# A change to a kernel

A Trainium2 kernel in raw Bass. Each change is traced through the code before it is run; then its result is given, and at the end why.

## The inputs

From the reference program:

~~~python
kernel_name = 'mk_lm_tower_d1_tok_ids256_r4_a0cb89'
~~~

The reference program's inputs, by name, type and shape:

~~~text
x: int32 [8, 512]
L0_tok_emb: float32 [64, 128]
L0_tok_W_upd: float32 [128, 128]
L0_tok_b_upd: float32 [128]
L0_tok_W_f: float32 [128, 128]
L0_tok_b_f: float32 [128]
L0_tok_decay_param: float32 [1]
L0_tok_norm_g: float32 [128]
L0_tok_norm_b: float32 [128]
L0_tok_cms_ln_g: float32 [4, 128]
L0_tok_cms_ln_b: float32 [4, 128]
L0_tok_cms_W1: float32 [4, 128, 512]
L0_tok_cms_b1: float32 [4, 512]
L0_tok_cms_W2: float32 [4, 512, 128]
L0_tok_cms_b2: float32 [4, 128]
L0_tok_head_W: float32 [128, 64]
L0_tok_head_b: float32 [64]
L0_attn_t: float32 [4]
L0_attn_w_qkv: float32 [64, 384]
L0_attn_mem_kv: float32 [2, 4, 32, 4]
L0_attn_w_out: float32 [128, 64]
L0_attn_b_out: float32 [64]
L0_attn_g_out: float32 [64]
L0_attn_g_pre: float32 [64]
L0_ffn_gamma: float32 [64]
L0_ffn_beta: float32 [64]
L0_ffn_Wr: float32 [64, 8]
L0_ffn_br: float32 [8]
L0_ffn_W1: float32 [8, 64, 128]
L0_ffn_b1: float32 [8, 128]
L0_ffn_W2: float32 [8, 128, 64]
L0_ffn_b2: float32 [8, 64]
~~~

## The kernel

This version passes the check below. Parts that the changes do not touch are left out, as marked.

~~~python
import concourse.bass as bass
from concourse import mybir
from contextlib import ExitStack
fp32 = mybir.dt.float32
fp32r = mybir.dt.float32r
i32 = mybir.dt.int32
u32 = mybir.dt.uint32
ALU = mybir.AluOpType
ACT = mybir.ActivationFunctionType
AX = mybir.AxisListType
P = 128
B, S, V = 8, 512, 64
NT = S // P
D, L = 128, 4
F = 4 * D // P
D2 = 64
HEADS, DH, NMEM = 4, 32, 4
E = 8
# ... lines 19 to 21 left out
LEAD = 6
REPEATS = 3
# ... lines 24 to 26 left out
HEAD_BANK = (7, 6)
# ... lines 28 to 39 left out
C_MK = 43
NCOL = 47
R_HEADB, R_BOUT, R_GOUT, R_BR, R_DECAY = 0, 64, 128, 192, 200
NROW = 201
K_ID, K_CEN, K_BLK, K_II, K_BACK8, K_VOC, K_SEL, K_HALF = 0, 128, 256, 384, 448, 456, 457, 465
# ... lines 45 to 50 stand in the diff
    return 2 * j + 5 if j < 3 else B + j
def q_bank(b):
    return 6 if b < 7 else 1
def product_bank(b):
    return 7 if b < 7 else 5
# ... lines 56 to 60 left out
    return 1 if b else 2
GROUPS = ((0, 4), (4, 2), (6, 2))
GROUP_OF = (0, 0, 0, 0, 1, 1, 2, 2)
def spread_bank(n):
# ... lines 65 to 72 stand in the diff
    def __init__(self, engine, semaphore):
        self.engine, self.semaphore, self.n = engine, semaphore, 0
    def inc(self, instruction):
        instruction.then_inc(self.semaphore, 1)
# ... lines 77 to 80 left out
def build(nc, tok_in, emb_in, wupd_in, wf_in, w1_in, w2_in, headw_in, cols_in, rows_in, cons_in,
          wqkv_in, wout_in, memv_in, wr_in, ew1_in, ew2_in, eb2_in, out_hbm):
    ctx = ExitStack()
    with ctx:
        def sb(name, shape, dt=fp32):
            return ctx.enter_context(nc.sbuf_tensor(name, shape, dt))
        def sem(name):
            return ctx.enter_context(nc.semaphore(name))
        x = sb("x", [P, B, S])
        w_all = sb("w_all", [P, L, 2, F, 2, P])
        hid = sb("hid", [P, 2, F, S])
        hid_hi = sb("hid_hi", [P, 2, F, S], fp32r)
        hid_lo = sb("hid_lo", [P, 2, F, S], fp32r)
        xn = sb("xn", [P, 2, S])
        xn_hi = sb("xn_hi", [P, 2, S], fp32r)
        xn_lo = sb("xn_lo", [P, 2, S], fp32r)
# ... lines 97 to 109 left out
        scratch = sb("scratch", [P, 8, S])
        rstd_row = sb("rstd_row", [P, 4, S])
# ... lines 112 to 134 left out
        ew1_raw = sb("ew1_raw", [P, E * P])
        ew1 = sb("ew1", [P, 2, E * P], fp32r)
        ew2_raw = sb("ew2_raw", [P, E, D2])
        ew2 = sb("ew2", [P, E, 2, D2], fp32r)
# ... lines 139 to 144 stand in the diff
        eb2_mix = sb("eb2_mix", [4 * E, D2])
        eb2 = sb("eb2", [P, P], fp32r)
        sel = sb("sel", [P, E], fp32r)
        br_fold = sb("br_fold", [P, E])
# ... lines 149 to 156 left out
        qT = sb("qT", [P, 2, S])
# ... lines 158 to 166 left out
        KEXP = S + NMEM
# ... lines 168 to 187 left out
        zst1 = two_rows(ew1_raw[:, :], 0, S)
# ... lines 189 to 197 left out
        z_all = hid_hi[:, :, :, :].rearrange("p a f s -> p (a f s)")
        wT_all = hid_lo[:, :, :, :].rearrange("p a f s -> p (a f s)")
        NHG, NSLOT = 8, 6
        hw_hi = weights_space[:, 5120:5120 + NSLOT * S].bitcast(fp32r)
# ... lines 202 to 204 left out
        def hw(s):
            return hid[:, 1, s, :] if s < 4 else x[:, s - 4, :]
        def hw_lo(s):
            if s < 4:
                return (xn_hi, xn_lo)[s // 2][:, s % 2, :]
            return weights_space[:, 4096 + (s - 4) * S:4096 + (s - 3) * S].bitcast(fp32r)
        ps = ctx.enter_context(nc.psum_tensor("ps", [P, 8, 512], fp32))
        bank = [ps[:, n, :] for n in range(8)]
        YB, TB, BB = 4, 6, 7
        def parts_of_row(b):
            return (slice(0, S),) if b < B - 1 else (slice(0, S // 2), slice(S // 2, S))
        def sum_bank(b, k):
            return bank[6 + b % 2] if b < B - 1 else bank[6 * k]
        ld = {n: sem("ld_" + n) for n in
              ("cons", "cols", "rows", "emb", "wupd", "wf", "w1", "w2", "headw", "wqkv", "wout",
               "memv", "wr", "ew1", "ew2", "eb2")}
# ... lines 221 to 225 left out
        tmem_done = sem("tmem_done")
        tanh_done = sem("tanh_done")
        tables_ready = sem("tables_ready")
        w1_scaled, w1_centred = sem("w1_scaled"), sem("w1_centred")
# ... lines 230 to 235 stand in the diff
        onehot_dve, onehot_pool = sem("onehot_dve"), sem("onehot_pool")
        decay_done, looked_up = sem("decay_done"), sem("looked_up")
        decay_copied, scanned, pre_ready = sem("decay_copied"), sem("scanned"), sem("pre_ready")
        x_t, stats_ready, rstd_ready = sem("x_transposed"), sem("stats_ready"), sem("rstd_ready")
# ... lines 240 to 251 left out
        kmax_ready, kexp_ready, v_ready = sem("kmax_ready"), sem("kexp_ready"), sem("v_ready")
        qsub_ready, qexp_ready, qn_ready = sem("qsub_ready"), sem("qexp_ready"), sem("qn_ready")
        k_t, kt_ready, q_t, qt_ready = sem("k_t"), sem("kt_ready"), sem("q_t"), sem("qt_ready")
        ctx_done, ctm_ready, m_done, m_ready = (sem("ctx_done"), sem("ctm_ready"), sem("m_done"),
                                                sem("m_ready"))
# ... lines 257 to 266 left out
        hw_ready, hwhi_act = sem("hw_ready"), sem("hwhi_act")
        hwlo_dve, hwlo_pool = sem("hwlo_dve"), sem("hwlo_pool")
        e2_done, y_done, y_copied = sem("e2_done"), sem("y_done"), sem("y_copied")
# ... lines 270 to 282 left out
        def _(sp):
            def load(name, dst, src):
                sp.dma_start(dst, src).then_inc(ld[name], 16)
            def load_tokens(c):
                piece = slice(c * (B * S // TOKC), (c + 1) * (B * S // TOKC))
# ... lines 288 to 307 left out
            load("ew1", ew1_raw[:, :], ew1_in)
            load("ew2", ew2_raw[:, :, :].rearrange("p e n -> p (e n)"), ew2_in)
            load("eb2", eb2_raw[:, :], eb2_in)
            for j in range(SPREAD_BY_PE, L * B):
                slot = j % 4
# ... lines 313 to 315 left out
                sp.dma_start(roots_hbm[slot].rearrange("(p t) -> p t", t=NT), rstd[:, slot, :]).then_inc(rstd_stored, 16)
                sp.wait_ge(rstd_stored, (j - SPREAD_BY_PE + 1) * 16)
                sp.wait_ge(normed, B + j - 3 + FREE)
                sp.dma_start(rstd_row[:, slot, :], roots_hbm[slot].partition_broadcast(P)).then_inc(rstd_loaded, 16)
            for b in range(B):
                dst = out_hbm[b, :, :].rearrange("(t p) c -> p t c", p=P)
                for k, part in enumerate(parts_of_row(b)):
# ... lines 323 to 328 left out
        def _(pool):
# ... lines 330 to 355 left out
            def inverse_root_of_row(n, slot):
                pool.wait_ge(stats_ready, n + 1 + FREE)
                st, vi = stats6[:, slot, :, :], var_in[:, slot, :, :]
# ... lines 359 to 368 left out
                pool.tensor_tensor(rstd[:, slot, :], vi[:, 0, :], two[:, 0:NT], ALU.mult).then_inc(rstd_ready, 1)
            def one_hot(n):
                pool.wait_ge(ld_tok[n], 16)
                pool.tensor_scalar(onehot[:, n * S:(n + 1) * S], toks[:, n * S:(n + 1) * S], vocab_id, None,
                                   ALU.is_equal).then_inc(onehot_pool, 1)
            pool.wait_ge(ld["cons"], 16)
# ... lines 375 to 381 left out
            pool.wait_ge(ld["w2"], 16)
# ... lines 383 to 414 left out
            def output_norm(b, k):
                pool.wait_ge(osum_ready, b + 1)
                v = own.inc(pool.tensor_scalar(e2o[:, k, :], osum[:, k, :], 1.0 / D2, 1e-24 / D2, ALU.mult, ALU.max))
                own.wait(v)
                pool.tensor_tensor(r2[:, k, :], e2o[:, k, :], mhalf[:, 0:NT], ALU.pow).then_inc(r2_ready, 1)
            def expert_norm(b, k):
                pool.wait_ge(mv1_ready, b + 1)
                mv, vi = mv1[:, k, :, :], h1v[:, k, :, :]
                v = own.inc(pool.tensor_scalar(vi[:, 0, :], mv[:, :, 1], 1.0 + EPS, EPS * EPS, ALU.mult, ALU.add))
                own.inc(pool.tensor_scalar(vi[:, 1, :], mv[:, :, 0], -1.0, None, ALU.mult))
                own.wait(v)
# ... lines 426 to 431 stand in the diff
                if b:
                    residual_base(b - 1)
            for m in range(FIRST_LAP, 0):
                a, e, f = m + 9, m + 6, m + 5
# ... lines 436 to 439 left out
                if e >= 0:
                    output_norm(e, e % 2)
                if a + 3 < B:
                    roots_of(a + 3)
                if a + 2 < B:
# ... lines 445 to 465 stand in the diff
            act.preload_act_table(ACT.Gelu)
            act.wait_ge(ld["rows"], 16)
            act.activation(small[:, 0:1], rows[:, R_DECAY:R_DECAY + 1], ACT.Tanh, scale=0.5).then_inc(tanh_done, 1)
            def decays(n):
# ... lines 470 to 489 left out
            act.wait_ge(ld["cols"], 16)
            decays(0)
            for n in range(B):
                if n + 1 < B:
                    decays(n + 1)
                if n == 3:
                    act.wait_ge(ld["w1"], 16)
                    w1_in(0)
                    w1_in(1)
                if n == 4:
                    act.wait_ge(ld["w2"], 16)
# ... lines 501 to 525 left out
            def projection_scale():
                for n in ("wqkv", "wr"):
                    act.wait_ge(ld[n], 16)
# ... lines 529 to 536 left out
            def expert_scale(h):
                if h == 0:
                    act.wait_ge(ld["ew1"], 16)
                act.activation(halves(ew1_g, h), halves(ew1_raw, h), ACT.Copy,
                               scale=cols[:, C_GAMMA:C_GAMMA + 1]).then_inc(late_scaled, 1)
            def first_layer_hi(h):
                act.wait_ge(late_scaled, 3 + h)
                act.activation(halves(ew1[:, 0, :], h), halves(ew1_g, h), ACT.Copy).then_inc(late_hi_ready, 1)
            def second_layer_hi():
                act.wait_ge(ld["ew2"], 16)
                act.activation(ew2[:, :, 0, :], ew2_raw[:, :, :], ACT.Copy).then_inc(late_hi_ready, 1)
            def expert_bias_hi():
                act.wait_ge(ld["eb2"], 16)
# ... lines 550 to 588 left out
            def exp_k(b, k):
                act.wait_ge(kmax_ready, b + 1)
                act.activation(kexp[:, k, 0:S], bank[4 * k + 1], ACT.Exp, bias=kstat[:, k, 1:2],
                               accum_out=kstat[:, k, 2:3])
                act.activation(kexp[:, k, S:S + NMEM], cols[:, C_MK:C_MK + NMEM], ACT.Exp,
# ... lines 594 to 607 left out
            def output_squares(b, k):
                act.wait_ge(o_done, b + 1)
                act.activation(tiles(osq[:, k, :]), o_view(b)[:, 0, :, :], ACT.Square).then_inc(osq_ready, 1)
            def ez_of(b, k):
                act.wait_ge(s1_ready, b + 1)
                if b >= 2:
                    act.wait_ge(ezlo_ready, b - 1)
                for t in range(NT):
                    tile = slice(t * D2, (t + 1) * D2)
                    last = act.activation(ezf[:, k, tile], h1[:, b, :][:, tile], ACT.Identity,
                                          bias=s1_shift[:, k, t:t + 1], scale=s1[:, k, t:t + 1])
                last.then_inc(ez_ready, 1)
# ... lines 620 to 623 left out
            def expert_z_turned(b):
                act.wait_ge(ez_t, b + 1)
                act.activation(z_all[:, b * S:(b + 1) * S], bank[ez_bank(b)], ACT.Copy).then_inc(eza_ready, 1)
            def gate(p):
                r = group(p)
                act.wait_ge(gap_ready, p + 1)
                act.activation(top[:, 5, r], top[:, 4, r], ACT.Tanh, scale=0.5).then_inc(gate_tanh, 1)
            def copy_gates(b):
                act.wait_ge(gates_t, b + 1)
                act.activation(wT_all[:, b * S:(b + 1) * S], bank[gates_bank(b)], ACT.Copy,
                               scale=0.5).then_inc(gates_copied, 1)
            def copy_sum(b):
                act.wait_ge(y_done, b + 1)
                for part in parts_of_row(b):
# ... lines 638 to 643 stand in the diff
                slot = n % NSLOT
                act.wait_ge(hw_ready, n + 1)
                act.activation(hw_hi[:, slot * S:(slot + 1) * S], hw(slot), ACT.Copy).then_inc(hwhi_act, 1)
            z_turned(0, 0)
# ... lines 648 to 650 left out
            for m in range(FIRST_LAP, -1):
                a, c, d, e, f = m + 9, m + 8, m + 7, m + 6, m + 5
                if e >= 0:
                    output_squares(e, e % 2)
# ... lines 655 to 658 left out
                if f >= 0:
                    ez_of(f, f % 2)
# ... lines 661 to 663 left out
                    z_hi(a + 2, a % 2)
                if 0 < a and a + 1 < B:
                    z_turned(a + 1, (a + 1) % 2)
                copy_v(a, a % 2)
# ... lines 668 to 723 stand in the diff
            own = Own(dve, own_dve)
            for free in (stats_ready, normed, scanned, out_ready):
                dve.sem_inc(free, FREE)
            dve.wait_ge(embt_done, 1)
            dve.tensor_copy(embT, bank[6][:, 0:P]).then_inc(embt_copied, 1)
            dve.wait_ge(ld["cols"], 16)
# ... lines 730 to 735 left out
            dve.wait_ge(ld["cons"], 16)
# ... lines 737 to 744 left out
            dve.wait_ge(ld["emb"], 16)
# ... lines 746 to 759 left out
            def row_stats(slot, waited):
                dve.wait_ge(x_t, waited)
                for t in range(NT):
                    last = dve.bn_stats(stats6[:, slot, t, :], bank[TB][:, t * P:(t + 1) * P])
                last.then_inc(stats_ready, 1)
            def one_hot(n):
                dve.wait_ge(ld_tok[n], 16)
                dve.tensor_scalar(onehot[:, n * S:(n + 1) * S], toks[:, n * S:(n + 1) * S], vocab_id, None,
# ... lines 768 to 835 left out
            def output_weights():
                v = own.inc(dve.tensor_scalar(bout_share[:, 0:D2], rows[:, R_BOUT:R_BOUT + D2], 1.0 / HEADS, None, ALU.mult))
                dve.wait_ge(ld["wout"], 16)
# ... lines 839 to 847 left out
            def first_layer_lo(h):
                part = slice(h * (E * P // 2), (h + 1) * (E * P // 2))
                dve.wait_ge(late_hi_ready, 3 + h)
                dve.tensor_tensor(ew1[:, 1, part], ew1_g[:, part], ew1[:, 0, part].bitcast(fp32),
                                  ALU.subtract).then_inc(late_weights, 1)
            def second_layer_lo():
                dve.wait_ge(late_hi_ready, 5)
                dve.tensor_tensor(ew2[:, :, 1, :], ew2_raw[:, :, :], ew2[:, :, 0, :].bitcast(fp32),
                                  ALU.subtract).then_inc(late_weights, 1)
# ... lines 857 to 865 left out
            def expert_bias(v):
                own.wait(v)
                dve.tensor_tensor(eb2[0:4 * E, 0:D2], eb2_mix[:, :], eb2_hi[:, :].bitcast(fp32),
                                  ALU.add).then_inc(late_weights, 1)
            def row_moments(src, st, out):
# ... lines 871 to 873 left out
                for t in range(NT):
                    last = dve.bn_aggr(out[:, t, :], st[:, t, :])
                return last
# ... lines 877 to 982 left out
            def masked_context(b, k):
                dve.wait_ge(ctx_done, b + 1)
                dve.tensor_tensor(ctm[:, k, :], bank[4 * k + 1][:, P:2 * P], blkmask, ALU.mult).then_inc(ctm_ready, 1)
            def scaled_m(b, k, v):
                own.wait(v)
                dve.wait_ge(m_done, b + 1)
                dve.scalar_tensor_tensor(mx_sb[:, b % 4, :], bank[4 * k + 1][:, 2 * P:3 * P], kstat[:, k, 5:6],
                                         bout_share[:, :], ALU.mult, ALU.add).then_inc(m_ready, 1)
            def output_sums(b, k):
                dve.wait_ge(osq_ready, b + 1)
                dve.reduce_sum(osum[:, k, :], tiles(osq[:, k, :]), AX.X).then_inc(osum_ready, 1)
            def scaled_output(b, k):
                dve.wait_ge(r2_ready, b + 1)
                dve.wait_ge(res_ready, b + 1)
                for t in range(NT):
                    tile = slice(t * D2, (t + 1) * D2)
                    last = dve.scalar_tensor_tensor(h1[:, b, :][:, tile], o_view(b)[:, 1, t, :], r2[:, k, t:t + 1],
                                                    h0[:, b, :][:, tile], ALU.mult, ALU.add)
                last.then_inc(h1_ready, 1)
            def residual_moments(b, k):
                dve.wait_ge(h1_ready, b + 1)
                row_moments(tiles(h1[:, b, :]), st1[:, k, :, :], mv1[:, k, :, :]).then_inc(mv1_ready, 1)
            def expert_z_lo(b, k):
                dve.wait_ge(ezhi_ready, b + 1)
                st = tiles(zst1[:, k, :], 2 * D2)
                dve.tensor_tensor(st[:, :, D2:2 * D2].bitcast(fp32r), tiles(ezf[:, k, :]), st[:, :, 0:D2],
                                  ALU.subtract).then_inc(ezlo_ready, 1)
# ... lines 1010 to 1015 left out
            def take_logits(p):
                l = lg[:, group(p), :]
                dve.wait_ge(router_done, p + 1)
                parts = bank[logits_bank(p)][:, 0:group_size(p) * 2 * E].rearrange("p (r h e) -> p r h e", h=2, e=E)
                chain(dve.tensor_tensor(l, parts[:, :, 0, :], br_fold[:, :].unsqueeze(1).broadcast_to([P, group_size(p), E]),
                                        ALU.add))
                dve.tensor_tensor(l, parts[:, :, 1, :], l, ALU.add).then_inc(logits_taken, 1)
            def first_max(p):
                r = group(p)
                l, e1 = (a[:, r, :] for a in (lg, eq1))
                dve.wait_ge(logits_taken, p + 1)
                chain(dve.reduce_max(top[:, 0, r], l, AX.X))
                own.inc(dve.tensor_tensor(e1, l, each(top[:, 0, r], p), ALU.is_equal))
                return own.n
            def first_hot(p, v):
                r = group(p)
                e1, o1 = (a[:, r, :] for a in (eq1, oh1))
                own.wait(v)
                chain(dve.tensor_tensor(e1, e1, later(p), ALU.mult))
                chain(dve.reduce_max(top[:, 1, r], e1, AX.X))
                own.inc(dve.tensor_tensor(o1, e1, each(top[:, 1, r], p), ALU.is_equal))
                return own.n
            def second_max(p, v):
                r = group(p)
                l, o1, e2 = (a[:, r, :] for a in (lg, oh1, eq2))
                own.wait(v)
                chain(dve.scalar_tensor_tensor(l, o1, -3e38, l, ALU.mult, ALU.add))
                chain(dve.reduce_max(top[:, 2, r], l, AX.X))
                dve.tensor_tensor(top[:, 4, r], top[:, 0, r], top[:, 2, r], ALU.subtract).then_inc(gap_ready, 1)
                own.inc(dve.tensor_tensor(e2, l, each(top[:, 2, r], p), ALU.is_equal))
                return own.n
            def second_hot(p, v):
                r = group(p)
                e2, o2 = (a[:, r, :] for a in (eq2, oh2))
                own.wait(v)
                chain(dve.tensor_tensor(e2, e2, later(p), ALU.mult))
                chain(dve.reduce_max(top[:, 3, r], e2, AX.X))
                own.inc(dve.tensor_tensor(o2, e2, each(top[:, 3, r], p), ALU.is_equal))
                return own.n
            def weights(p, v):
                r = group(p)
                o1, o2, total, gap, w = (a[:, r, :] for a in (oh1, oh2, eq1, eq2, wgt))
                own.wait(v)
                own.inc(dve.tensor_tensor(total, o1, o2, ALU.add))
                chain(dve.tensor_tensor(gap, o1, o2, ALU.subtract))
                dve.wait_ge(gate_tanh, p + 1)
                chain(dve.tensor_tensor(w, gap, each(top[:, 5, r], p), ALU.mult))
                own.inc(dve.tensor_tensor(w, w, total, ALU.add))
                return own.n
            def gates_out(p, v):
                r = group(p)
                twice = wgt[:, r, :].unsqueeze(2).broadcast_to([P, group_size(p), 2, E])
                parts = w_pad[:, r, 0:4 * E].rearrange("p r (c n) -> p r c n", c=2)
                own.wait(v)
                chain(dve.tensor_copy(parts[:, :, :, 0:E].bitcast(fp32r), twice))
                dve.tensor_tensor(parts[:, :, :, E:2 * E].bitcast(fp32r), twice, parts[:, :, :, 0:E],
                                  ALU.subtract).then_inc(gates_ready, 1)
            def dve_job(n):
                slot = n % NSLOT
                dve.wait_ge(eg_done, n + 1)
                dve.wait_ge(wb_done, n + 1)
                dve.tensor_tensor(hw(slot), hg(n % NHG), bank[spread_bank(n)],
# ... lines 1078 to 1084 stand in the diff
                for k, part in enumerate(parts_of_row(b)):
                    t = slice(part.start // P, part.stop // P)
                    halves, row = tiles(sum_bank(b, k), P)[:, t, :], tiles(h1[:, b, :])[:, t, :]
                    dve.wait_ge(yt_done, b + k + 1)
                    v = own.inc(dve.tensor_tensor(row, halves[:, :, 0:D2], row, ALU.add))
# ... lines 1090 to 1092 left out
            for m in range(FIRST_LAP, -1):
# ... lines 1094 to 1096 left out
                if e >= 0:
                    output_sums(e, e % 2)
# ... lines 1099 to 1104 left out
                if c >= 0:
                    masked_context(c, c % 2)
                if f >= 0:
                    expert_z_lo(f, f % 2)
# ... lines 1109 to 1112 left out
                if e >= 0:
                    scaled_output(e, e % 2)
# ... lines 1115 to 1117 left out
                    scaled_m(c, c % 2, v_total[c])
                if e >= 0:
                    residual_moments(e, e % 2)
                if a == 1:
# ... lines 1122 to 1185 stand in the diff
        def _(pe):
            def mm(out, lhsT, rhs, start=True, stop=True):
                return pe.matmul(out, lhsT, rhs, start=start, stop=stop)
            pe.wait_ge(ld["cons"], 16)
            pe.wait_ge(ld["emb"], 16)
            pe.transpose(bank[6][:, 0:P], emb2, ident).then_inc(embt_done, 1)
            pe.wait_ge(ld["wupd"], 16)
            pe.wait_ge(embt_copied, 1)
            mm(bank[7][:, 0:P], wupd, embT).then_inc(u_done, 1)
            pe.wait_ge(ld["wf"], 16)
            pe.wait_ge(ld["cols"], 16)
            pe.wait_ge(u_ready, 2)
            mm(bank[4][:, 0:1], centre, cols[:, C_BF:C_BF + 1])
            mm(bank[5][:, 0:P], uT, wf).then_inc(tmem_done, 1)
            def turn(src, ready, count, n, every_fourth=False):
# ... lines 1201 to 1203 left out
                for t in range(NT):
                    part = fourths[:, t, :] if every_fourth else src[:, t * P:(t + 1) * P]
                    last = pe.transpose(bank[TB][:, t * P:(t + 1) * P], part, ident)
                last.then_inc(x_t, 1)
            def broadcast(slot, n):
                pe.wait_ge(rstd_ready, n + 1)
                pe.wait_ge(normed, n + FREE)
                for t in range(NT):
                    last = pe.transpose(bank[BB][:, t * P:(t + 1) * P], rstd[:, slot, t:t + 1].broadcast_to([P, P]), ident)
                last.then_inc(rstd_bc, 1)
            def look_up(n):
                row = onehot[:, n * S:(n + 1) * S]
                if n in POOL_ROWS:
                    pe.wait_ge(onehot_pool, POOL_ROWS.index(n) + 1)
                else:
                    pe.wait_ge(onehot_dve, sum(k not in POOL_ROWS for k in range(n + 1)))
                if n >= 2:
                    pe.wait_ge(decay_copied, n - 1)
                mm(bank[n % 2], tab[:, 0, :], row).then_inc(decay_done, 1)
                if n >= 2:
                    pe.wait_ge(scanned, n - 1 + FREE)
                mm(bank[2 + n % 2], tab[:, 1, :], row).then_inc(memory_looked_up, 1)
            def look_up_embedding(n):
                if n >= 1:
                    pe.wait_ge(pre_ready, n)
                mm(bank[4], tab[:, 2, :], onehot[:, n * S:(n + 1) * S]).then_inc(looked_up, 1)
            def keep_clock_at(n, to):
                for _ in range(REPEATS):
                    mm(to[:, 2 * L * F:S], tab[:, 2, :], onehot[:, n * S + 2 * L * F:(n + 1) * S])
            def bias_fold(l):
                for f in range(F):
                    last = mm(bank[5][:, l * F + f:l * F + f + 1], w1_raw[:, l, f * P:(f + 1) * P],
                              cols[:, C_LNB + l:C_LNB + l + 1])
            def centre_w1(l):
# ... lines 1238 to 1246 left out
                mm(bank[W1_BANK[l]], centre, scratch[:, 4 + l, :]).then_inc(w1_centred, 1)
            def expert_fold(experts, router=False):
                beta = cols[0:D2, C_BETA:C_BETA + 1]
                first = L * F
                for e in experts:
                    last = mm(bank[5][:, first + e:first + e + 1], ew1_raw[0:D2, e * P:(e + 1) * P], beta)
                if router:
                    last = mm(bank[5][:, first + E:first + 2 * E], beta.broadcast_to([D2, P]), wr_raw[0:D2, :])
                    last.then_inc(folds_done, 1)
            for _ in range(2):
                mm(bank[3][:, 0:448], ident, cons[:, 0:448])
# ... lines 1258 to 1263 left out
            for n in range(1, B):
# ... lines 1265 to 1277 left out
                if n == 3:
                    pe.wait_ge(ld["w1"], 16)
# ... lines 1280 to 1283 left out
                if n == 4:
                    for name in ("ew1", "wr"):
                        pe.wait_ge(ld[name], 16)
# ... lines 1287 to 1304 left out
            def up(j):
                pe.wait_ge(xlo_ready, j + 1)
                for f in range(F):
# ... lines 1308 to 1311 left out
                    mm(bank[f], hi, xn_hi[:, j % 2, :], stop=False)
                    mm(bank[f], hi, xn_lo[:, j % 2, :], start=False, stop=False)
                    mm(bank[f], lo, xn_hi[:, j % 2, :], start=False).then_inc(mm1_done, 1)
            def down(j):
                if j % B == 0:
                    pe.wait_ge(w2_lo_ready, W2_ORDER.index(j // B) + 1)
# ... lines 1318 to 1323 left out
                for f in range(F):
# ... lines 1325 to 1328 left out
                    mm(bank[YB + j % 2], hi, hid_hi[:, j % 2, f, :], start=f == 0, stop=False)
                    mm(bank[YB + j % 2], hi, hid_lo[:, j % 2, f, :], start=False, stop=False)
                    last = mm(bank[YB + j % 2], lo, hid_hi[:, j % 2, f, :], start=False, stop=f == F - 1)
                last.then_inc(mm2_done, 1)
            def head(b):
# ... lines 1334 to 1336 left out
                for t in range(NT):
                    last = mm(bank[HEAD_BANK[b % 2]][:, t * D2:(t + 1) * D2], x[:, b, t * P:(t + 1) * P], headw[:, :])
                last.then_inc(head_done, 1)
            for j in range(L * B):
# ... lines 1341 to 1353 left out
                if j == L * B - EARLY_HEADS:
                    pe.wait_ge(ld["headw"], 16)
                    pe.wait_ge(normed, B + SPREAD_BY_PE + FREE)
                if j == L * B - EARLY_HEADS + 1:
                    pe.wait_ge(stats_ready, B * (L + 1) + FREE)
                if j >= L * B - EARLY_HEADS:
# ... lines 1360 to 1365 stand in the diff
                return last
            turned = dict(q=0, ez=0, logits=0, gates=0)
            def wait_turned():
                if turned["q"]:
                    pe.wait_ge(qt_ready, turned["q"])
                if turned["ez"]:
                    pe.wait_ge(eza_ready, turned["ez"])
                if turned["logits"]:
                    pe.wait_ge(logits_taken, turned["logits"])
                if turned["gates"]:
                    pe.wait_ge(gates_copied, turned["gates"])
# ... lines 1377 to 1379 left out
            def keys(b, k):
                kb = bank[4 * k + 1]
                pe.wait_ge(zt_ready, b + 1)
                if b >= 2:
                    pe.wait_ge(m_ready, b - 1)
                mm(kb, wqkv[:, 0, P:2 * P], zt[:, k, :], stop=False)
                mm(kb, wqkv[:, 1, P:2 * P], zt[:, k, :], start=False).then_inc(k_done, 1)
            def queries_and_values(b, k):
# ... lines 1388 to 1390 left out
                for t in range(NT):
                    for h in range(2):
                        w = wqkv[:, h, :].rearrange("p (c n) -> p c n", c=3)[:, 0:3:2, :]
                        last = mm(qv_view[:, t, :, :], zt[:, k, t * P:(t + 1) * P], w, start=h == 0, stop=h == 1)
                last.then_inc(qv_done, 1)
            def k_transposes(b, k):
# ... lines 1397 to 1400 left out
                pe.transpose(bank[4 * k + 1][0:NMEM, 0:P], kexp[:, k, S:S + NMEM], ident).then_inc(k_t, 1)
            def context(b, k):
# ... lines 1403 to 1405 left out
                for t in range(NT):
                    mm(cb, v_sb[:, k, t * P:(t + 1) * P], kT[:, k, t * P:(t + 1) * P], start=t == 0, stop=False)
                mm(cb, memv[:, :], memT[0:NMEM, k, :], start=False).then_inc(ctx_done, 1)
            def q_transposes(b, k):
                pe.wait_ge(qn_ready, b + 1)
                wait_turned()
                to = bank[q_bank(b)]
                for t in range(NT):
                    last = pe.transpose(to[:, t * P:(t + 1) * P], q_sb[:, b, t * P:(t + 1) * P], ident)
                last.then_inc(q_t, 1)
                turned["q"] += 1
# ... lines 1417 to 1422 stand in the diff
                    mm(spare, wqkv[:, 0, P:2 * P], zt[:, 1 - c % 2, :])
            def attend(b, k):
                pe.wait_ge(m_ready, b + 1)
                pe.wait_ge(qt_ready, b + 1)
                if 1 <= b < 7:
                    pe.wait_ge(h1_ready, b)
                for t in range(NT):
                    last = mm(o_view(b)[:, :, t, :], qT[:, k, t * P:(t + 1) * P],
                              mx_sb[:, b % 4, :].rearrange("p (w c) -> p w c", w=2))
                last.then_inc(o_done, 1)
            def expert_z_transposes(b, k):
                pe.wait_ge(ezlo_ready, b + 1)
                wait_turned()
                turn_z(zst1[:, k, :], bank[ez_bank(b)]).then_inc(ez_t, 1)
                turned["ez"] += 1
            def logits(p):
                wait_turned()
                to = bank[logits_bank(p)]
                for r in range(group_size(p)):
                    s0 = (GROUPS[p][0] * NT + r) * P
                    last = mm(to[:, r * 2 * E:(r + 1) * 2 * E], z_all[:, s0:s0 + P],
                              wr[:, :, :].rearrange("p h e -> p (h e)"))
                last.then_inc(router_done, 1)
                turned["logits"] += 1
            def turn_gates(b):
                pe.wait_ge(gates_ready, GROUP_OF[b] + 1)
                pe.wait_ge(pad_zeroed, 1)
                if b:
                    wait_turned()
                to = bank[gates_bank(b)]
                for t in range(NT):
# ... lines 1454 to 1461 stand in the diff
                    pe.wait_ge(eg_done, n - 1)
                mm(bank[HIDDEN_BANK[n % 2]], ew1[:, 0, e * P:(e + 1) * P], row_of(z_all, n), stop=False)
                mm(bank[HIDDEN_BANK[n % 2]], ew1[:, 1, e * P:(e + 1) * P], row_of(z_all, n), start=False).then_inc(e1_done, 1)
            pe.wait_ge(gelu_done, (L * B - 1) * F + 1)
            z_transposes(0, 0)
            down(L * B - 1)
            for n in ("wout", "memv"):
                pe.wait_ge(ld[n], 16)
# ... lines 1470 to 1473 left out
            for m in range(FIRST_LAP, -1):
# ... lines 1475 to 1479 left out
                if d >= 0:
                    q_transposes(d, d % 2)
                if a + 1 < B:
                    z_transposes(a + 1, (a + 1) % 2)
                if c >= 0:
                    context(c, c % 2)
                keep_clock(c)
                if c >= 0:
# ... lines 1488 to 1493 stand in the diff
                    head(7)
                if a + 1 < B:
                    keys(a + 1, (a + 1) % 2)
                if a == 0:
                    head(5)
                if a + 1 < B:
                    queries_and_values(a + 1, (a + 1) % 2)
# ... lines 1501 to 1517 stand in the diff
                    pe.wait_ge(h1_ready, B)
                if n >= 2 and n != 2 * E:
                    pe.wait_ge(hw_ready, last_use(n, spread_bank) + 1)
                mm(bank[spread_bank(n)], sel[:, e:e + 1].broadcast_to([P, P]), row_of(wT_all, n)).then_inc(wb_done, 1)
            def bias_sum(n):
                b = n // E
                if b >= 2:
                    pe.wait_ge(out_ready, b - 1 + FREE)
# ... lines 1526 to 1536 stand in the diff
                    last.then_inc(y_done, 1)
            def turn_sum(b):
                if b == B - 1:
                    pe.wait_ge(out_ready, b + FREE)
                for k, part in enumerate(parts_of_row(b)):
                    pe.wait_ge(y_copied, b + k + 1)
                    for t in range(part.start // P, part.stop // P):
                        last = pe.transpose(sum_bank(b, k)[:, t * P:(t + 1) * P], y_sb[:, b % 2, t * P:(t + 1) * P], ident)
# ... lines 1545 to 1585 stand in the diff
    from concourse.bass_utils import run_bass_kernel_spmd
    a = {n: np.asarray(t) for n, t in inputs.items()}
    tok = {n[7:]: t for n, t in a.items() if n.startswith("L0_tok_")}
    att = {n[8:]: t for n, t in a.items() if n.startswith("L0_attn_")}
# ... lines 1590 to 1609 left out
    arrays = {
        "tokens": a["x"].reshape(B * S),
# ... lines 1612 to 1632 left out
    out = nc.dram_tensor("out", (B, S, D2), fp32, kind="ExternalOutput").ap()
# ... lines 1634 to 1636 left out
~~~

## The check

Each version is built for the chip and then run in the instruction-level simulator with its race detector on. The run must end, and the outputs must be finite and agree with the reference within bounds. A version can fail by a data race, a semaphore race, a deadlock, NaN or inf, wrong values, a read of memory that it has not written, or a refusal by the build. The simulator fills memory that was never written with NaN and refuses most reads of bytes that still belong to an earlier tile.

## Change 1, to the kernel above

~~~diff
--- before.py
+++ after.py
@@ -45,6 +45,8 @@
 NCON = 466
 LO_BY_DVE = (0, 2, 4, 6)
 UNITS = B * E
+WHOLE = (E + 3, 2 * E + 3, UNITS - 1)
+WHOLE_EXPERTS = (3, E - 1)
 def place_in(n):
     return n if n < 4 else 2 * n - 4
 def place_ffn(j):
@@ -65,8 +67,12 @@
     return (2, 3)[n % 2] if n < 2 * E else (2, 3, 5)[(n - 2 * E + 2) % 3]
 def last_use(n, bank_of):
     return max(k for k in range(n) if bank_of(k) == bank_of(n))
+def whole(n):
+    return n in WHOLE
+def rounded(n):
+    return sum(not whole(k) for k in range(n))
 def lo_by_dve(n):
-    return n % E in LO_BY_DVE or n == UNITS - 1
+    return not whole(n) and (n % E in LO_BY_DVE or n == UNITS - 1)
 def units_by_dve(n):
     return sum(lo_by_dve(k) for k in range(n))
 class Own:
@@ -139,6 +145,7 @@
         wr_raw = sb("wr_raw", [P, E])
         wr_g = sb("wr_g", [P, E])
         wr = sb("wr", [P, 2, E], fp32r)
+        w2_whole = sb("w2_whole", [P, len(WHOLE_EXPERTS), P])
         eb2_raw = sb("eb2_raw", [4 * E, D2])
         eb2_hi = sb("eb2_hi", [4 * E, D2], fp32r)
         eb2_lo = sb("eb2_lo", [4 * E, D2])
@@ -230,6 +237,7 @@
         w1_hi_ready, w1_lo_ready = sem("w1_hi_ready"), sem("w1_lo_ready")
         w2_hi_ready, w2_lo_ready = sem("w2_hi_ready"), sem("w2_lo_ready")
         folds_done, folds_ready = sem("folds_done"), sem("folds_ready")
+        whole_ready = sem("whole_ready")
         late_scaled, late_hi_ready = sem("late_scaled"), sem("late_hi_ready")
         wout_gained = sem("wout_gained")
         wqkv_ready, late_weights = sem("wqkv_ready"), sem("late_weights")
@@ -426,6 +434,10 @@
                 v = own.inc(pool.tensor_tensor(s1[:, k, :], vi[:, 0, :], mhalf[:, 0:NT], ALU.pow))
                 own.wait(v)
                 pool.tensor_tensor(s1_shift[:, k, :], vi[:, 1, :], s1[:, k, :], ALU.mult).then_inc(s1_ready, 1)
+            pool.wait_ge(ld["ew2"], 16)
+            for k, e in enumerate(WHOLE_EXPERTS):
+                pool.tensor_copy(w2_whole[:, k, 0:D2], ew2_raw[:, e, :]).then_inc(whole_ready, 1)
+            pool.memset(w2_whole[:, :, D2:P], 0.0).then_inc(whole_ready, 1)
             for b in range(3):
                 roots_of(b)
                 centred(b)
@@ -445,21 +457,21 @@
                     residual_base(a + 2)
             def hidden_lo(n):
                 slot = n % NSLOT
-                pool.wait_ge(hwhi_act, n + 1)
+                pool.wait_ge(hwhi_act, rounded(n + 1))
                 pool.tensor_tensor(hw_lo(slot), hw(slot), hw_hi[:, slot * S:(slot + 1) * S].bitcast(fp32),
                                    ALU.subtract).then_inc(hwlo_pool, 1)
             for n in range(UNITS):
-                if n == 4:
+                if n == 3:
                     expert_norm(5, 1)
                 if n == 7:
                     output_norm(6, 0)
+                if n == E + 2:
+                    output_norm(7, 1)
                 if n == E + 3:
-                    output_norm(7, 1)
-                if n == E + 4:
                     expert_norm(6, 0)
-                if n == E + 7:
+                if n == 2 * E + 1:
                     expert_norm(7, 1)
-                if not lo_by_dve(n):
+                if not whole(n) and not lo_by_dve(n):
                     hidden_lo(n)
         @block.scalar
         def _(act):
@@ -638,6 +650,8 @@
                     act.activation(y_sb[:, b % 2, part], bank[6 + b % 2][:, part], ACT.Copy).then_inc(y_copied, 1)
             def gelu(n):
                 act.wait_ge(e1_done, n + 1)
+                if n >= NHG:
+                    act.wait_ge(hw_ready, n - NHG + 1)
                 act.activation(hg(n % NHG), bank[HIDDEN_BANK[n % 2]], ACT.Gelu,
                                bias=eb1_fold[:, n % E:n % E + 1]).then_inc(eg_done, 1)
             def hidden_hi(n):
@@ -668,56 +682,61 @@
                 if f >= 0:
                     expert_z_turned(f)
                 exp_q(a, a % 2)
+            output_squares(5, 1)
             act.preload_act_table(ACT.Gelu)
-            output_squares(5, 1)
             gelu(0)
             k_turned(7, 1)
             q_turned(6, 0)
             gelu(1)
+            gate(0)
             gelu(2)
             ez_of(4, 0)
             ez_hi(4, 0)
             gelu(3)
+            copy_gates(0)
             gelu(4)
-            gate(0)
+            expert_z_turned(4)
             gelu(5)
-            copy_gates(0)
             for n in range(UNITS + SKEW + 2):
                 m, u = divmod(n, E)
                 if u == SKEW + 1 and n >= E:
                     copy_sum(m - 1)
                 if n + LEAD < UNITS:
                     gelu(n + LEAD)
-                if 1 <= n <= UNITS:
+                if 1 <= n <= UNITS and not whole(n - 1):
                     hidden_hi(n - 1)
-                if n == 1:
+                if n == 2:
                     q_turned(7, 1)
-                if n == 3:
-                    expert_z_turned(4)
-                if n == 6:
+                if n in (4, 8):
+                    copy_gates(n // 4)
+                if n == 5:
                     output_squares(6, 0)
                 if n == 7:
                     ez_of(5, 1)
-                if n == E:
+                if n == E + 1:
                     ez_hi(5, 1)
                     output_squares(7, 1)
-                if n == E + 2:
+                if n == E + 5:
                     expert_z_turned(5)
-                if n == E + 6:
+                if n == 2 * E - 1:
                     ez_of(6, 0)
-                if n == E + 7:
+                if n == 2 * E + 1:
                     ez_hi(6, 0)
-                if n == 2 * E + 2:
+                if n == 2 * E + 4:
+                    copy_gates(3)
+                if n == 2 * E + 6:
+                    ez_of(7, 1)
+                if n == 2 * E + 7:
                     expert_z_turned(6)
-                if n == 2 * E + 3:
-                    ez_of(7, 1)
-                if n == 2 * E + 4:
+                if n == 3 * E:
                     ez_hi(7, 1)
-                if n == 2 * E + 7:
+                if n == 4 * E - 2:
                     expert_z_turned(7)
-                if u == 3 and m in (2, 4):
-                    gate(m // 2)
-                if u == 5 and m + 1 < B:
+                if n == 2 * E + 5:
+                    gate(1)
+                if n == 5 * E:
+                    gate(2)
+                if u == 5 and 3 <= m < B - 1:
                     copy_gates(m + 1)
         @block.vector
         def _(dve):
@@ -1078,7 +1097,7 @@
                                   ALU.mult).then_inc(hw_ready, 1)
             def hidden_lo(n):
                 slot = n % NSLOT
-                dve.wait_ge(hwhi_act, n + 1)
+                dve.wait_ge(hwhi_act, rounded(n + 1))
                 dve.tensor_tensor(hw_lo(slot), hw(slot), hw_hi[:, slot * S:(slot + 1) * S].bitcast(fp32),
                                   ALU.subtract).then_inc(hwlo_dve, 1)
             def output(b):
@@ -1122,64 +1141,59 @@
                     head_out(7)
                 if a < 3:
                     head_moments(a + 5)
+            output_sums(5, 1)
             take_logits(0)
             v = first_max(0)
             v = first_hot(0, v)
-            output_sums(5, 1)
             v = second_max(0, v)
             v = second_hot(0, v)
             v = weights(0, v)
             gates_out(0, v)
+            expert_z_lo(4, 0)
+            masked_context(7, 1)
             v_total[7] = softmaxes(7, 1)
-            masked_context(7, 1)
             for n in range(UNITS + E + 1):
                 m, u = divmod(n, E)
                 if n < UNITS:
                     dve_job(n)
                 if n == 1:
-                    expert_z_lo(4, 0)
+                    scaled_output(5, 1)
                 if n == 2:
-                    scaled_output(5, 1)
-                if n == 3:
+                    residual_moments(5, 1)
                     scaled_m(7, 1, v_total[7])
-                    residual_moments(5, 1)
-                if n == 7:
+                if n == 6:
                     output_sums(6, 0)
                 if n == E:
+                    scaled_output(6, 0)
+                if n == E + 1:
+                    residual_moments(6, 0)
+                if n == E + 2:
                     expert_z_lo(5, 1)
-                if n == E + 1:
-                    scaled_output(6, 0)
-                if n == E + 2:
-                    residual_moments(6, 0)
                     output_sums(7, 1)
                 if n == E + 5:
                     scaled_output(7, 1)
                 if n == E + 6:
                     residual_moments(7, 1)
-                if n == E + 7:
+                if n == 2 * E + 2:
                     expert_z_lo(6, 0)
-                if n == 2 * E + 5:
+                if n == 3 * E + 1:
                     expert_z_lo(7, 1)
-                if m in (1, 3):
-                    p = (m + 1) // 2
-                    if u == 4:
-                        take_logits(p)
-                    if u == 5:
-                        v = first_max(p)
+                if n in (2 * E + 1, 4 * E + 4):
+                    p = 1 if n < 3 * E else 2
+                    take_logits(p)
+                    v = first_max(p)
+                if n in (2 * E + 3, 4 * E + 5):
+                    v = first_hot(p, v)
+                if n in (2 * E + 4, 4 * E + 6):
+                    v = second_max(p, v)
+                if n in (2 * E + 5, 4 * E + 7):
+                    v = second_hot(p, v)
+                if n in (2 * E + 7, 5 * E + 1):
+                    v = weights(p, v)
+                if n in (3 * E, 5 * E + 2):
+                    gates_out(p, v)
                 if u == 0 and n >= 2 * E:
                     output(m - 2)
-                if m in (2, 4):
-                    p = m // 2
-                    if u == 0:
-                        v = first_hot(p, v)
-                    if u == 2:
-                        v = second_max(p, v)
-                    if u == 3:
-                        v = second_hot(p, v)
-                    if u == 5:
-                        v = weights(p, v)
-                    if u == 6:
-                        gates_out(p, v)
                 if 1 <= n <= UNITS and lo_by_dve(n - 1):
                     hidden_lo(n - 1)
         @block.tensor
@@ -1360,6 +1374,8 @@
                     head(j - (L * B - EARLY_HEADS))
                 if j:
                     down(j - 1)
+            def row_of(buf, n):
+                return buf[:, n // E * S:(n // E + 1) * S]
             def turn_z(src, dst):
                 for t in range(NT):
                     last = pe.transpose(dst[:, t * P:(t + 1) * P], src[:, t * P:(t + 1) * P], ident)
@@ -1417,6 +1433,10 @@
             def projected_context(b, k):
                 pe.wait_ge(ctm_ready, b + 1)
                 mm(bank[4 * k + 1][:, 2 * P:3 * P], ctm[:, k, :], wout[:, :]).then_inc(m_done, 1)
+            def keep_clock_beside(times):
+                pe.wait_ge(late_weights, 4)
+                for _ in range(times):
+                    mm(bank[5], ew1[:, 0, 0:P], row_of(z_all, 0))
             def keep_clock(c):
                 spare = bank[4 - 4 * (c % 2)]
                 for _ in range(REPEATS):
@@ -1454,8 +1474,6 @@
                     last = pe.transpose(to[:, t * P:(t + 1) * P], w_pad[:, b * NT + t, :], ident)
                 last.then_inc(gates_t, 1)
                 turned["gates"] = b + 1
-            def row_of(buf, n):
-                return buf[:, n // E * S:(n // E + 1) * S]
             def hidden(n):
                 e = n % E
                 if n >= 2:
@@ -1488,6 +1506,8 @@
                     projected_context(c, c % 2)
                 if f >= 0:
                     expert_z_transposes(f, f % 2)
+                if a == B - 1:
+                    keep_clock_beside(2)
                 if d >= 0:
                     attend(d, d % 2)
                 if a == 1:
@@ -1501,17 +1521,23 @@
                 if a == 0:
                     head(6)
             logits(0)
-            pe.wait_ge(late_weights, 4)
             hidden(0)
+            keep_clock_beside(2)
             k_transposes(7, 1)
             q_transposes(6, 0)
             pe.wait_ge(kt_ready, B)
             hidden(1)
             context(7, 1)
-            for n in range(2, LEAD):
-                hidden(n)
+            hidden(2)
+            keep_clock_beside(2)
+            hidden(3)
+            keep_clock_beside(2)
+            hidden(4)
+            keep_clock_beside(3)
             pe.wait_ge(qsub_ready, B)
             turn_gates(0)
+            expert_z_transposes(4, 0)
+            hidden(5)
             def spread_gates(n):
                 e = n % E
                 if n == 2 * E:
@@ -1526,11 +1552,18 @@
                 mm(bank[6 + b % 2], eb2[:, :], row_of(wT_all, n), stop=False)
             def second_products(n):
                 b, e, slot = n // E, n % E, n % NSLOT
+                if whole(n):
+                    pe.wait_ge(whole_ready, len(WHOLE_EXPERTS) + 1)
+                    pe.wait_ge(hw_ready, n + 1)
+                    last = mm(bank[6 + b % 2], w2_whole[:, WHOLE_EXPERTS.index(e), :], hw(slot), start=False, stop=e == E - 1)
+                    if e == E - 1:
+                        last.then_inc(y_done, 1)
+                    return
                 w = ew2[:, e, :, :].rearrange("p h n -> p (h n)")
                 if lo_by_dve(n):
                     pe.wait_ge(hwlo_dve, units_by_dve(n + 1))
                 else:
-                    pe.wait_ge(hwlo_pool, n + 1 - units_by_dve(n + 1))
+                    pe.wait_ge(hwlo_pool, rounded(n + 1) - units_by_dve(n + 1))
                 mm(bank[6 + b % 2], w, hw_hi[:, slot * S:(slot + 1) * S], start=False, stop=False)
                 last = mm(bank[6 + b % 2], w, hw_lo(slot), start=False, stop=e == E - 1)
                 if e == E - 1:
@@ -1545,41 +1578,44 @@
                     last.then_inc(yt_done, 1)
             for n in range(UNITS + SKEW + 4):
                 m, u = divmod(n, E)
-                if n + LEAD < UNITS:
-                    hidden(n + LEAD)
                 if n < UNITS:
                     if u == 0:
                         pe.wait_ge(gates_copied, m + 1)
-                    if n == 0:
-                        wait_turned()
                     if n == E + SKEW:
                         pe.wait_ge(h1_ready, 7)
                     spread_gates(n)
+                if n + LEAD < UNITS:
+                    hidden(n + LEAD)
                 if u == SKEW and m < B:
                     bias_sum(m * E)
-                if u == 4 and m + 1 < B:
-                    turn_gates(m + 1)
                 if n == 0:
-                    q_transposes(7, 1)
                     projected_context(7, 1)
                 if n == 2:
-                    expert_z_transposes(4, 0)
-                if n == 4:
+                    q_transposes(7, 1)
+                if n == 5:
                     attend(6, 0)
+                if n == E + 1:
+                    attend(7, 1)
+                if n in (4, 8):
+                    turn_gates(n // 4)
+                if n == 2 * E + 4:
+                    turn_gates(3)
+                if u == 4 and 3 <= m < B - 1:
+                    turn_gates(m + 1)
                 if SKEW <= n < UNITS + SKEW:
                     second_products(n - SKEW)
                 if u == SKEW + 3 and n >= E:
                     turn_sum(m - 1)
-                if n == 7:
-                    attend(7, 1)
-                if n == E + 1:
+                if n == E + 5:
                     expert_z_transposes(5, 1)
                 if n == 2 * E + 1:
+                    logits(1)
+                if n == 3 * E:
                     expert_z_transposes(6, 0)
-                if n == 2 * E + 6:
+                if n == 4 * E - 1:
                     expert_z_transposes(7, 1)
-                if u == 3 and m in (1, 3):
-                    logits((m + 1) // 2)
+                if n == 4 * E + 3:
+                    logits(2)
 def kernel(**inputs):
     import numpy as np
     import concourse.bacc as bacc
~~~

### Trace

1. The diff in order:
- `WHOLE` = (11, 19, 63), `WHOLE_EXPERTS` = (3, 7), with helpers `whole` and `rounded`. `lo_by_dve` excludes whole units.
- New buffer `w2_whole` [P, 2, 128] fp32 and semaphore `whole_ready`.
- Pool: three writes of `w2_whole`, a recounted `hwhi_act` wait, and moved norms.
- ACT: a `hw_ready` wait in `gelu`, skipped `hidden_hi`, and moved gates, `ez` and copies.
- DVE: a recounted `hwhi_act` wait; the router steps, `expert_z_lo` and `masked_context(7, 1)` move.
- PE: `row_of` moved up, `keep_clock_beside` writing bank 5, a new prologue order, a whole branch in `second_products`, and a new loop order.

2. Who writes `w2_whole` before its read? The two `tensor_copy` calls fill columns 0:64 for experts 3 and 7, and the memset fills 64:128 for both. Each adds 1 to `whole_ready`, giving 3, and PE waits for `len(WHOLE_EXPERTS) + 1` = 3. 11 % 8 and 19 % 8 are 3 and 63 % 8 is 7, so `.index(e)` finds each. The operands are fp32 on both sides, with 128 stationary columns and 512 moving, into one bank; that is within the matmul limits. The growth is 1024 bytes per partition; the total cannot be formed. Whether anything aliases `ew2_raw` lies in left-out lines.

3. Do the round counts agree? `hidden_hi(n-1)` is skipped for units 10+1, 18+1 and 62+1. For n = 12, `rounded(13)` = 13 - 1 = 12, and ACT has issued units 0..10 and 12, which is 12. For n = 20, `rounded(21)` = 21 - 2 = 19, which matches. Low parts: Pool handles units that are neither whole nor DVE's, and PE waits for `rounded(n + 1) - units_by_dve(n + 1)`. For n = 5 that is 6 - 3 = 3 (units 1, 3, 5), which matches. For n = 13 it is 13 - 7 = 6 (units 1, 3, 5, 7, 9, 13), also a match. Unit 63 leaves `lo_by_dve`, and no lo wait is made for it.

4. Can `hg` be overwritten too early now that some `hidden_hi` calls are gone? `gelu(n)` for n >= 8 waits `hw_ready` >= n - 7, which means `dve_job(n - 8)` is done. For n = 19 that is 12, so job 11 has read `hg(3)`. The new wait closes this.

5. Can slot 5 of `hw` be rewritten while PE reads it for unit 11? `dve_job(17)` waits `wb_done` >= 18, the increment of `spread_gates(17)`. `second_products(11)` is issued in trip 11 + SKEW. The tests `u == SKEW + 3` with u <= 7 only make sense for SKEW <= 4, so it is issued at trip 15 or earlier. MATMULs complete in program order on TensorE, as the Trainium skill's page "TensorE: Matmul & The Clock Gate" states. The read is over before the slot is rewritten.

6. Does the new PE prologue deadlock with ACT? `hidden(2)` needs `eg_done` 1, `hidden(3)` needs 2, `hidden(4)` needs 3 and `hidden(5)` needs 4. ACT reaches gelu(3) before `copy_gates(0)`, which needs `gates_t` 1. PE issues `turn_gates(0)` after `hidden(4)`, which needs only gelu(2). `expert_z_transposes(4, 0)` needs `ezlo_ready` 5, fed by `ez_hi(4, 0)` ahead of gelu(3), and in `wait_turned` needs `gates_copied` 1, ahead of gelu(4). No cycle appears in the printed lines.

7. `keep_clock_beside` runs `mm(bank[5], ew1[:, 0, 0:P], row_of(z_all, 0))` over all 512 columns with start=True. Its only wait is `late_weights` >= 4. Bank 5 is `bank[4 * k + 1]` for k = 1, the bank of every odd row, row 7 included. Each call has to be checked against row 7's contents.

8. First call, lap a = 7: bank 5 holds the keys of row 7 from `keys(7, 1)` in lap 6. The readers are the maximum on DVE and `exp_k(7, 1)` on ACT. PE has by then waited `ezlo_ready` 4 in `expert_z_transposes(3, 1)`, which follows `ez_of(3)` on ACT. Whether `exp_k(7)` precedes that `ez_of` is in left-out lines, so this call stays undecided. The second call, after `hidden(0)`, comes before `k_transposes(7, 1)` and depends on the same readers.

9. Third call. PE order is `context(7, 1)`, `hidden(2)`, `keep_clock_beside(2)`. Where does the context of row 7 live? `masked_context(b, k)` reads `bank[4 * k + 1][:, P:2 * P]` after `ctx_done` >= b + 1, so with (7, 1) it reads bank 5, columns 128:256. The clock matmuls cover columns 0:512 of that bank. For safety, PE would have to see `ctm_ready` >= 8 before them.

10. Does some wait stand in for it? Between `context(7, 1)` and the clock matmuls PE waits only on `eg_done` >= 1 from `hidden(2)` and `late_weights` >= 4. `eg_done` 1 is gelu(0), issued on ACT before `k_turned(7, 1)`, and says nothing of the DVE read. The `ctm_ready` wait is in `projected_context(7, 1)`, at trip 0 of the later loop, after every clock call.

11. Could DVE be early by its own chain? DVE issues `expert_z_lo(4, 0)` ahead of `masked_context(7, 1)`. That waits `ezhi_ready` 5, from `ez_hi(4, 0)`, which ACT runs after gelu(2), which waits `e1_done` 3 = `hidden(2)`. The DVE read therefore cannot begin until `hidden(2)` is finished, exactly when PE is free to run the clock matmuls. The context is overwritten or read during the write. The two later groups (after `hidden(3)` and `hidden(4)`) write bank 5 again, just as unguarded. "PSUM — Partial Sum Buffer" adds that a TensorE write and a VectorE read of one bank and quadrant at once is a collision, and these share all 128 partitions.

12. Remaining places: `attend(7, 1)` and `projected_context(7, 1)` follow the last clock call on PE, so they are not overwritten by it. In the main loop, spread bank 5 starts at n >= 16 behind `h1_ready` >= 8, since `pe.wait_ge(h1_ready, B)` stands in `spread_gates`. Moving `spread_gates` before `hidden(n + LEAD)` only reorders PE work into different banks.

13. Weighing: the count changes and `w2_whole` close. The bank 5 write after `context(7, 1)` has no order against DVE's read in `masked_context(7, 1)`, on any schedule. The values of row 7 would also be wrong, but the unordered write and read are met first by the race detector. The forecast is a data race on PSUM bank 5.

Verdict before the run: it fails with a data race (chance of passing: 4 in 100).

### Result

The version failed with a data race.

~~~text
PsumBankConflict: PSUM bank conflict (core 0): PE WRITE(ps) and the earlier Activation READ(ps) both use PSUM bank 5, partitions 0-31, and nothing orders them: the earlier instruction is Activation instruction #356 and engine PE is only synchronized with Activation instructions through #355.
Prior Instruction I-1635 : ACT Activation wait:S[kmax_ready]>=8 out=[dt.float32@scratch_set+3076:[[4096, 128], [1, 512]], dt.float32@kstat_set+8:[[12, 128], [1, 1]]] in=[dt.float32@ps_set+2560:[[4096, 128], [1, 512]], dt.float32@kstat_set+7:[[12, 128], [1, 1]], 1, 0] func=ActivationFunctionType.Exp 
Current Instruction I-5504 :  PE Matmult wait:S[late_weights]>=4 out=[dt.float32@ps_set+2560:[[4096, 128], [1, 512]]] in=[dt.float32r@hid_hi_set:[[4096, 128], [1, 512]], dt.float32r@ew1_set:[[2048, 128], [1, 128]]] start_tensor_calc=True stop_tensor_calc=True tile_size=(128, 128) tile_position=(0, 0) 
~~~

## Trying a fix

PE's clock matmul, which waits for `late_weights` >= 4, writes all of bank 5 (offset 2560 = 5 * 512), while `exp_k(7, 1)`, Activation instruction #356 waiting for `kmax_ready` >= 8, reads it. PE is synchronized only through #355. That is the call in lap a = 7, which step 8 left undecided. `keys(7, 1)` had filled the bank in lap 6. The calls from `hidden(2)` on meet `masked_context(7, 1)`, as steps 9 to 11 found. `keep_clock_beside`, added by the change, set it off. A repair must give every clock matmul a destination whose last reader is finished. The bank of the next `hidden(n)` is such a place directly before that unit, behind its waits; retargeting covers all five calls.

~~~diff
--- before.py
+++ after.py
@@ -1434,8 +1434,10 @@
                 pe.wait_ge(ctm_ready, b + 1)
                 mm(bank[4 * k + 1][:, 2 * P:3 * P], ctm[:, k, :], wout[:, :]).then_inc(m_done, 1)
-            def keep_clock_beside(times):
+            def keep_clock_beside(n, times):
                 pe.wait_ge(late_weights, 4)
+                if n >= 2:
+                    pe.wait_ge(eg_done, n - 1)
                 for _ in range(times):
-                    mm(bank[5], ew1[:, 0, 0:P], row_of(z_all, 0))
+                    mm(bank[HIDDEN_BANK[n % 2]], ew1[:, 0, 0:P], row_of(z_all, 0))
             def keep_clock(c):
                 spare = bank[4 - 4 * (c % 2)]
@@ -1507,6 +1509,4 @@
                 if f >= 0:
                     expert_z_transposes(f, f % 2)
-                if a == B - 1:
-                    keep_clock_beside(2)
                 if d >= 0:
                     attend(d, d % 2)
@@ -1522,20 +1522,21 @@
                     head(6)
             logits(0)
+            keep_clock_beside(0, 2)
             hidden(0)
-            keep_clock_beside(2)
             k_transposes(7, 1)
             q_transposes(6, 0)
             pe.wait_ge(kt_ready, B)
+            keep_clock_beside(1, 2)
             hidden(1)
             context(7, 1)
             hidden(2)
-            keep_clock_beside(2)
+            keep_clock_beside(3, 2)
             hidden(3)
-            keep_clock_beside(2)
+            keep_clock_beside(4, 2)
             hidden(4)
-            keep_clock_beside(3)
             pe.wait_ge(qsub_ready, B)
             turn_gates(0)
             expert_z_transposes(4, 0)
+            keep_clock_beside(5, 3)
             hidden(5)
             def spread_gates(n):
~~~

Each clock group now writes the bank that the directly following `hidden(n)` overwrites with start=True, after the same `eg_done` wait, so it adds no hazard that `hidden(n)` lacks. It reads only `ew1` and row 0 of `z_all`, which the units read too. `late_weights` is still awaited before `hidden(0)`; no count or buffer changes. The remaining risk is another fault of the reordered loops, in banks chosen by left-out lines, that the early stop hid. Chance of passing: 77 in 100.

The patched version passed the check.

The run confirms that the patched lines pass; the patched version was not run on a chip. The patch cures the fault by moving the writes off bank 5. The value of `HIDDEN_BANK` stands in left-out lines; that it does not name bank 5, and that its banks are free before units 0 and 1, is inferred from the pass. It gives up the filler in lap a = 7 and in the `eg_done` waits. "after the same `eg_done` wait" is false for units 0 and 1, which have none. "That is the call in lap a = 7" is likely, since the message names no call. No single hunk was tested alone.

## Why change 1 failed

Matmuls whose result nobody wants still write PSUM. Each write must be ordered after the last read of the bank and quadrants that it writes, whichever engine reads them, and a wait for the matmul's own operands need not give that order. The laps' older filler, `keep_clock`, writes bank 0 or 4; the calls that give `keep_clock_at` its bank are left out.

The rule comes from the message, and the Trainium skill's "PSUM — Partial Sum Buffer" supports it: a TensorE write and a ScalarE read at once in one bank and quadrant is a hardware error, and readers mostly get wrong data. A chip is exposed to that, or to overwritten keys; not run.

The trace in hindsight. The forecast was right. Step 7 found the helper, bank and missing wait. Step 8 named the reported reader, `exp_k(7, 1)`, but left the calls ahead of it "undecided" because its place in the lap is left out; the result settles that a clock matmul is not ordered after that read. Steps 9 to 11 instead rested the verdict on the third call against `masked_context(7, 1)`. That race is also in the printed code, since `ctm_ready` 8 is awaited only later, but the run stopped before reporting it. The patched version does not have it: its clock matmuls write the bank of the unit that follows them. Step 12's "into different banks" rested on left-out bank constants, and step 5's bound on SKEW was inferred.

To carry over. When filler matmuls are added to keep TensorE busy, list every reader of the target bank's current contents at each call site and find the wait by which PE sees each one finish; a wait for the filler's own operands, such as `late_weights`, need not order any of them.
